# A change to a kernel

A Trainium2 kernel in Tile for eight cores. Each change is traced through the code before it is run; then its result is given, and at the end why.

## The inputs

From the reference program:

~~~python
kernel_name = 'mk_prb_d1_jaxref_r8_8b841f'
~~~

The reference program's inputs, by name, type and shape, before any split over the cores:

~~~text
L0_attn_x: bfloat16 [4, 1024, 128]
L0_attn_W_in: bfloat16 [128, 128]
L0_attn_Kx: bfloat16 [64, 1, 3]
L0_attn_Kz: bfloat16 [64, 1, 3]
L0_attn_W_xproj: bfloat16 [24, 64]
L0_attn_W_dt: bfloat16 [64, 8]
L0_attn_b_dt: bfloat16 [64]
L0_attn_A_log: bfloat16 [64, 8]
L0_attn_D: bfloat16 [64]
L0_attn_W_out: bfloat16 [128, 128]
L0_ffn_w12: bfloat16 [8, 512, 128]
L0_ffn_w3: bfloat16 [8, 128, 256]
L0_ffn_gate_w: bfloat16 [8, 128]
~~~

## The kernel

This version passes the check below.

~~~python
import ml_dtypes
import numpy as np
import concourse.bass as bass
from concourse import mybir
from concourse.libnrt import PhysicalAddress
from concourse.replica_groups import get_dma_mask_from_physical, logical_to_physical_core_id
A = mybir.ActivationFunctionType
OP = mybir.AluOpType
BF = mybir.dt.bfloat16
F32 = mybir.dt.float32
ALL = ("core_a", "core_b", "hbm")
LNEXP = "natural_log_exp_and_others"
SILU = "silu_and_others"
def input_shard_spec():
    return {
        "L0_attn_x": (("core_a", "core_b"), None, None),
        "L0_attn_W_dt": ("hbm", None),
        "L0_attn_b_dt": ("hbm",),
        "L0_attn_A_log": ("hbm", None),
        "L0_ffn_w12": (ALL, None, None),
        "L0_ffn_w3": (ALL, None, None),
    }
def _phys(arm, rank):
    return logical_to_physical_core_id(arm.logical - arm.logical % 8 + rank)
def _mask(arm, src, dst):
    return get_dma_mask_from_physical(_phys(arm, src), _phys(arm, dst))
def _consts():
    c = np.zeros((128, 128 + 64 + 256 + 256), np.float32)
    c[:, :128] = np.eye(128)
    for k in range(2):
        for p in range(128):
            c[p, 128 + 32 * k + 16 * k + p // 8] = -1.0
        for h in range(2):
            for ch in range(16):
                c[32 * h + 16 * k + ch, 192 + 128 * k + 8 * ch:192 + 128 * k + 8 * ch + 8] = 1.0
    c[:, 576:] = 1.0
    for h in range(2):
        for s in range(8):
            c[32 * h + s, 448 + s:576:8] = 1.0
    return c.astype(ml_dtypes.bfloat16)
ON_POOL = (3, 4, 5, 6, 7, 8, 9)
PRE = 4
POOL_GATES = (3, 4, 5, 6, 7)
def kernel(tc, ins, outs):
    nc = tc.nc
    E = mybir.EngineType
    x = ins["L0_attn_x"]
    out = outs[0]
    cscratch = nc.dram_tensor("cscratch", [64, 512], BF)
    cdram = nc.inline_tensor(_consts(), name="consts")
    with (
        tc.sbuf_pool(name="sb", bufs=1) as sb,
        tc.psum_pool(name="ps", bufs=1) as ps,
        tc.manual_schedule(engines={E.PE, E.Activation, E.DVE, E.Pool, E.SP}),
    ):
        def T(shape, dt, name):
            return sb.tile(shape, dt, name=name)
        def P(tag, shape, dt, name):
            return ps.tile(shape, dt, name=name, tag=tag, bufs={"m": 1, "h1": 2, "h2": 3, "po": 2}[tag])
        X = T([128, 4, 2, 128], BF, "X")
        Xo = T([128, 2, 2, 128], BF, "Xo")
        w12n = T([128, 2, 2, 128], BF, "w12n")
        w3n = T([128, 256], BF, "w3n")
        cst = T([128, 704], BF, "cst")
        win = T([128, 128], BF, "win")
        kk = T([128, 3], BF, "kk")
        wx0 = T([24, 64], BF, "wx0")
        al = T([128, 2], BF, "al")
        bdt = T([64, 1], BF, "bdt")
        wdtn = T([32, 8], BF, "wdtn")
        won = T([128, 128], BF, "won")
        dcb = T([128, 1], BF, "dcb")
        gwn = T([8, 128], BF, "gwn")
        ident = cst[:, :128]
        def xsrc(h):
            return x[0, 512 * h:512 * h + 512, :].rearrange("(b p j) d -> p b j d", p=128, j=2)
        nc.sync.dma_start(out=X[:, 0:2], in_=xsrc(0))
        nc.scalar.dma_start(out=X[:, 2:4], in_=xsrc(1))
        nc.sync.dma_start(out=w12n[:], in_=ins["L0_ffn_w12"][0].rearrange("(g p j) d -> p g j d", g=2, j=2))
        nc.scalar.dma_start(out=cst[:], in_=cdram[:])
        nc.sync.dma_start(out=w3n[:], in_=ins["L0_ffn_w3"][0])
        nc.scalar.dma_start(out=win[:], in_=ins["L0_attn_W_in"][:, :])
        nc.gpsimd.dma_start(out=kk[0:64, :], in_=ins["L0_attn_Kx"][:, 0, :])
        nc.gpsimd.dma_start(out=kk[64:128, :], in_=ins["L0_attn_Kz"][:, 0, :])
        nc.scalar.dma_start(out=wx0[:], in_=ins["L0_attn_W_xproj"][:, :])
        nc.gpsimd.dma_start(out=al[:], in_=ins["L0_attn_A_log"][:, :].flatten().rearrange("(k p) -> p k", k=2))
        nc.gpsimd.dma_start(out=gwn[:], in_=ins["L0_ffn_gate_w"][:, :])
        nc.gpsimd.dma_start(out=wdtn[:], in_=ins["L0_attn_W_dt"][:, :])
        pid = nc.partition_id(engines=[E.SP, E.DVE])
        half = pid % 2
        nc.sync.dma_start(
            out=Xo[:],
            in_=x[0, bass.ds(half * 512, 512), :].rearrange("(b p j) d -> p b j d", p=128, j=2),
        )
        nc.sync.dma_start(out=won[:], in_=ins["L0_attn_W_out"][:, :])
        nc.gpsimd.memset(dcb[:], 1.0)
        for h in range(2):
            nc.gpsimd.dma_start(out=bdt[32 * h:32 * h + 32, :], in_=ins["L0_attn_b_dt"][:].unsqueeze(1))
        nc.gpsimd.dma_start(out=dcb[0:64, :], in_=ins["L0_attn_D"][:].unsqueeze(1))
        nc.scalar.preload_act_table_set(LNEXP)
        eps = T([128, 1], F32, "eps")
        nc.vector.memset(eps[:], 1e-5)
        xnT = T([128, 1026], BF, "xnT")
        nc.vector.memset(xnT[:, 0:1], 0.0)
        nc.vector.memset(xnT[:, 1025:1026], 0.0)
        zeros = T([128, 512], BF, "zeros")
        nc.vector.memset(zeros[:], 0.0)
        def warm(dst, n):
            for _ in range(n):
                nc.tensor.matmul(dst, lhsT=zeros[:, :dst.shape[0]], rhs=zeros[:, :dst.shape[1]], start=True, stop=True,
                                 skip_group_check=True)
        wall = T([128, 8, 768], BF, "wall")
        ysend = T([32, 1024], BF, "ysend")
        yall = T([32, 2, 8, 512], BF, "yall")
        res = [T([128, 256], BF, f"res{b}") for b in range(2)]
        rall = [T([128, 8, 256], BF, f"rall{b}") for b in range(2)]
        with tc.collective(replica_groups=[list(range(8))],
                           shared_outs=[wall[:], yall[:], rall[0][:], rall[1][:]], sems=5) as cc:
            s_w, s_y0, s_y1, s_0, s_1 = cc.sems
            pwm = P("h2", [128, 512], F32, "pwm")
            warm(pwm[:], 5)
            pe1 = P("po", [128, 6, 128], BF, "pe1")
            for g in range(2):
                for j in range(2):
                    nc.tensor.transpose(pe1[:, 2 * g + j, :], w12n[:, g, j, :], ident)
            for j in range(2):
                nc.tensor.transpose(pe1[:, 4 + j, :], w3n[:, j::2], ident)
            warm(pwm[:], 2)
            st = T([128, 8, 6], F32, "st")
            rstd = T([128, 8], F32, "rstd")
            nb = T([128, 8], F32, "nb")
            m2 = T([128, 8], F32, "m2")
            d1 = T([128, 8], F32, "d1")
            q1 = T([128, 8], F32, "q1")
            lv = T([128, 8], F32, "lv")
            xn = T([128, 8, 128], BF, "xn")
            Xv = X[:].rearrange("p b j d -> p (b j) d")
            for i in range(8):
                nc.vector.bn_stats(st[:, i, :], Xv[:, i, :])
            nc.vector.tensor_tensor(d1[:], st[:, :, 1], st[:, :, 4], op=OP.subtract)
            nc.vector.tensor_tensor(q1[:], st[:, :, 2], st[:, :, 5], op=OP.add)
            nc.vector.tensor_tensor(d1[:], d1[:], d1[:], op=OP.mult)
            nc.vector.scalar_tensor_tensor(q1[:], d1[:], 32.0, q1[:], op0=OP.mult, op1=OP.add)
            nc.vector.tensor_tensor(m2[:], st[:, :, 1], st[:, :, 4], op=OP.add)
            a_abs = T([128, 2], F32, "a_abs")
            nc.scalar.activation(a_abs[:], al[:], A.Abs)
            a_e = T([128, 2], F32, "a_e")
            nc.scalar.activation(a_e[:], a_abs[:], A.Exp, scale=-1.0)
            a_l = T([128, 2], F32, "a_l")
            nc.scalar.activation(a_l[:], a_e[:], A.Ln, bias=1.0)
            nc.scalar.activation(lv[:], q1[:], A.Ln, scale=1.0 / 128, bias=eps[:])
            nc.scalar.activation(rstd[:], lv[:], A.Exp, scale=-0.5)
            wsend = T([128, 768], BF, "wsend")
            nc.scalar.activation(wsend[:], pe1[:].rearrange("p a b -> p (a b)"), A.Copy)
            inc = cc.remote_dma_broadcast_einops(wall[:], wsend[:], remote_sem=s_w, repeat="R p f -> S p R f")
            cc.wait_inc(s_w, inc, acquire=[wall[:]])
            nc.scalar.preload_act_table_set(SILU)
            wxr = T([24, 2, 2, 32], BF, "wxr")
            nc.vector.tensor_copy(wxr[:, :, 0, :], wx0[:, bass.ds(half * 32, 32)].unsqueeze(1).to_broadcast([24, 2, 32]))
            nc.vector.tensor_copy(wxr[:, :, 1, :], wx0[:, bass.ds(32 - half * 32, 32)].unsqueeze(1).to_broadcast([24, 2, 32]))
            pxw = P("m", [128, 24], BF, "pxw")
            nc.tensor.transpose(pxw[:], wxr[:].rearrange("r a b c -> r (a b c)"), cst[0:24, 0:24])
            pdt = P("h2", [8, 32], BF, "pdt")
            nc.tensor.transpose(pdt[:], wdtn[:], cst[0:32, 0:32])
            pgw = P("h2", [128, 8], BF, "pgw")
            nc.tensor.transpose(pgw[:], gwn[:], cst[0:8, 0:8])
            kf = T([128, 3], F32, "kf")
            nc.vector.tensor_copy(kf[:], kk[:])
            wk = T([128, 3, 128], BF, "wk")
            for k in range(3):
                nc.vector.tensor_scalar(wk[:, k, :], win[:], kf[:, k:k + 1], None, op0=OP.mult)
            nc.vector.scalar_tensor_tensor(nb[:], m2[:], -0.5, rstd[:], op0=OP.mult, op1=OP.mult)
            pw = P("po", [128, 3, 128], BF, "pw")
            for k in range(3):
                nc.tensor.transpose(pw[:, k, :], wk[:, k, :], ident)
            pr = P("h2", [128, 4, 128], BF, "pr")
            for i in range(4):
                nc.tensor.transpose(pr[:, i, :], Xo[:, i // 2, i % 2, :], ident)
            px = [P("h1", [128, 4, 128], BF, f"px{h}") for h in range(2)]
            wkR = T([128, 3, 64], BF, "wkR")
            wkT = T([128, 3, 128], BF, "wkT")
            def norm(eng, i):
                eng.tensor_scalar(xn[:, i, :], Xv[:, i, :], rstd[:, i:i + 1], nb[:, i:i + 1], op0=OP.mult, op1=OP.add)
            for i in (3, 7):
                norm(nc.gpsimd, i)
            for i in (0, 1, 2):
                norm(nc.vector, i)
            gwT = T([128, 8], BF, "gwT")
            nc.vector.tensor_copy(gwT[:], pgw[:])
            nc.vector.tensor_copy(wkR[:, :, 0:32], pw[:, :, bass.ds(half * 32, 32)])
            for i in (4, 5, 6):
                norm(nc.vector, i)
            nc.vector.tensor_copy(wkR[:, :, 32:64], pw[:, :, bass.ds(32 - half * 32, 32)])
            for i in range(8):
                nc.tensor.transpose(px[i // 4][:, i % 4, :], xn[:, i, :], ident)
            wdtT = T([8, 32], BF, "wdtT")
            nc.vector.tensor_copy(wdtT[:], pdt[:])
            wbc = T([128, 2, 16], BF, "wbc")
            nc.vector.tensor_copy(wbc[:], pxw[:, 8:24].unsqueeze(1).to_broadcast([128, 2, 16]))
            def xnT_out(h):
                return xnT[:, 1 + 512 * h:513 + 512 * h].rearrange("q (b p j) -> q b j p", b=2, j=2)
            nc.scalar.activation(xnT_out(0), px[0][:].rearrange("q (b j) p -> q b j p", b=2), A.Copy)
            xr = T([128, 4, 128], BF, "xr")
            nc.scalar.activation(xr[:], pr[:], A.Copy)
            nc.vector.tensor_copy(xnT_out(1), px[1][:].rearrange("q (b j) p -> q b j p", b=2))
            nc.scalar.activation(wkT[:], pw[:], A.Copy)
            bdf = T([64, 1], F32, "bdf")
            nc.gpsimd.tensor_copy(bdf[:], bdt[:])
            dcf = T([128, 1], F32, "dcf")
            nc.gpsimd.tensor_copy(dcf[:], dcb[:])
            pg = P("h2", [128, 5, 8], F32, "pg")
            nc.tensor.matmul(pg[:, 4, :], lhsT=cst[:, 576:704], rhs=gwT[:], start=True, stop=False, skip_group_check=True)
            pc = P("h1", [128, 512], F32, "pc")
            warm(pc[:], 3)
            for i in range(4):
                nc.tensor.matmul(pg[:, i, :], lhsT=xr[:, i, :], rhs=gwT[:], start=False, stop=(i == 3), skip_group_check=True)
            rsto = T([128, 4], F32, "rsto")
            nc.vector.tensor_copy(rsto[:], rstd[:, bass.ds(half * 4, 4)])
            mo = T([128, 4], F32, "mo")
            nc.vector.tensor_copy(mo[:], m2[:, bass.ds(half * 4, 4)])
            xnTo = T([128, 514], BF, "xnTo")
            nc.vector.tensor_copy(xnTo[:], xnT[:, bass.ds(half * 512, 514)])
            cor = T([128, 4, 8], F32, "cor")
            nc.vector.tensor_tensor(cor[:], pg[:, 4:5, :].to_broadcast([128, 4, 8]), mo[:].unsqueeze(2).to_broadcast([128, 4, 8]), op=OP.mult)
            sc = T([128, 4, 8], F32, "sc")
            nc.vector.scalar_tensor_tensor(sc[:], cor[:], -0.5, pg[:, 0:4, :], op0=OP.mult, op1=OP.add)
            top = T([128, 4, 8], F32, "top")
            for i in range(4):
                nc.vector.max(top[:, i, :], sc[:, i, :])
            mid = T([128, 4], F32, "mid")
            nc.vector.tensor_tensor(mid[:], top[:, :, 0], top[:, :, 1], op=OP.add)
            mk = T([128, 4, 8], F32, "mk")
            nc.vector.tensor_tensor(mk[:], sc[:], top[:, :, 1:2].to_broadcast([128, 4, 8]), op=OP.is_ge)
            th = T([128, 4, 8], F32, "th")
            nc.vector.scalar_tensor_tensor(th[:], mid[:].unsqueeze(2).to_broadcast([128, 4, 8]), -0.5, sc[:],
                                           op0=OP.mult, op1=OP.add)
            nc.vector.tensor_tensor(th[:], th[:], rsto[:].unsqueeze(2).to_broadcast([128, 4, 8]), op=OP.mult)
            for h in range(2):
                for k in range(3):
                    nc.tensor.matmul(pc[64 * h:64 * h + 64, :], lhsT=wkR[:, k, :], rhs=xnT[:, 512 * h + k:512 * h + k + 512],
                                     start=(k == 0), stop=(k == 2))
            xb = T([128, 512], BF, "xb")
            nc.scalar.activation(xb[:], pc[:], A.Silu)
            xe = T([128, 2, 1024], BF, "xe")
            for h in range(2):
                for k in range(2):
                    nc.sync.dma_start(
                        out=xe[:, k, 512 * h:512 * h + 512],
                        in_=xb[64 * h + 16 * k:64 * h + 16 * k + 16, :].unsqueeze(1).to_broadcast([16, 8, 512]))
            pmd = P("m", [128, 32], F32, "pmd")
            nc.tensor.matmul(pmd[:], lhsT=wxr[0:8].rearrange("r a b c -> r (a b c)"), rhs=wdtT[:], start=True, stop=True)
            wdt = T([128, 32], BF, "wdt")
            nc.vector.tensor_copy(wdt[:], pmd[:])
            nc.scalar.activation(th[:], th[:], A.Tanh)
            xF = T([128, 2, 2, 128], BF, "xF")
            nc.vector.tensor_copy(xF[:], xnTo[:, 1:513].rearrange("q (b p j) -> q b j p", b=2, j=2))
            gt = T([128, 4, 8], BF, "gt")
            nc.vector.scalar_tensor_tensor(gt[:], th[:], 1.0, mk[:], op0=OP.add, op1=OP.mult)
            pbc = P("po", [64, 512], F32, "pbc")
            warm(pbc[:], 2)
            for h in range(2):
                nc.tensor.matmul(pbc[32 * h:32 * h + 32, :], lhsT=wbc[64 * h:64 * h + 64].rearrange("q r n -> q (r n)"),
                                 rhs=xb[64 * h:64 * h + 64, :], start=True, stop=True)
            pgt = P("h1", [8, 4, 128], BF, "pgt")
            for i in range(4):
                nc.tensor.transpose(pgt[:, i, :], gt[:, i, :], ident)
            bct = T([64, 512], BF, "bct")
            nc.scalar.activation(bct[:], pbc[:], A.Tanh)
            nc.sync.dma_start(out=cscratch[:, :], in_=bct[:])
            gtT = T([8, 512], BF, "gtT")
            nc.vector.tensor_scalar(gtT[:], pgt[:].rearrange("e i p -> e (i p)"), 0.5, None, op0=OP.mult)
            gbc = T([128, 8, 512], BF, "gbc")
            for e in POOL_GATES:
                (nc.gpsimd if e < 6 else nc.sync).dma_start(out=gbc[:, e, :], in_=gtT[e:e + 1, :].unsqueeze(1).to_broadcast([1, 128, 512]))
            be = T([128, 1024], BF, "be")
            ce = T([128, 1024], BF, "ce")
            for n, dst in ((0, be), (8, ce)):
                for h in range(2):
                    nc.sync.dma_start(
                        out=dst[:, 512 * h:512 * h + 512],
                        in_=cscratch[32 * h + n:32 * h + n + 8, :].unsqueeze(0).to_broadcast([16, 8, 512]))
            xg = T([128, 8, 512], BF, "xg")
            xFf = xF[:].rearrange("q b j p -> q (b j p)")
            units = [(b, e) for b in range(2) for e in range(8)]
            hids, sl1s = {}, {}
            h1s, h2s = {}, {}
            def mm1(i, tag="h1"):
                b, e = units[i]
                h1s[i] = P(tag, [128, 2, 256], F32, "h1")
                for c in range(2):
                    nc.tensor.matmul(h1s[i][:, c, :], lhsT=wall[:, e, 128 * c:128 * c + 128],
                                     rhs=xF[:, b].rearrange("q j p -> q (j p)"), start=(c == 0), stop=(c == 1), skip_group_check=True)
            def mm2(i, fill=0):
                b, e = units[i]
                h2s[i] = P("h2", [128, 2, 256], F32, "h2")
                warm(h2s[i][:].rearrange("p c t -> p (c t)"), fill)
                for c in range(2):
                    nc.tensor.matmul(h2s[i][:, c, :], lhsT=wall[:, e, 256 + 128 * c:384 + 128 * c],
                                     rhs=xg[:, e, 256 * b:256 * b + 256], start=(c == 0), stop=(c == 1), skip_group_check=True)
            def silu(i):
                sl1s[i] = sb.tile([128, 2, 256], BF, name="sl1", tag="sl1", bufs=10)
                nc.scalar.activation(sl1s[i][:], h1s[i][:], A.Silu)
            def mult(i):
                hid = sb.tile([128, 2, 256], BF, name="hid", tag="hid", bufs=10)
                hids[i] = hid
                if i in ON_POOL:
                    h2c = sb.tile([128, 2, 256], BF, name="h2c", tag="h2c", bufs=6)
                    nc.scalar.activation(h2c[:], h2s[i][:], A.Copy)
                    nc.gpsimd.tensor_tensor(hid[:], h2c[:], sl1s[i][:], op=OP.mult)
                else:
                    nc.vector.tensor_tensor(hid[:], h2s[i][:], sl1s[i][:], op=OP.mult)
            def down(i):
                b, e = units[i]
                for j in range(2):
                    for c in range(2):
                        nc.tensor.matmul(po[b][:, j, :], lhsT=hids[i][:, c, 128 * j:128 * j + 128],
                                         rhs=wall[:, e, 512 + 128 * c:640 + 128 * c], start=False, stop=False, skip_group_check=True)
            def gate_psum(e):
                pgb = P("h2", [128, 512], F32, "pgb")
                nc.tensor.matmul(pgb[:], lhsT=cst[0:8, e:e + 1].to_broadcast([8, 128]), rhs=gtT[:], start=True, stop=True)
                nc.vector.tensor_tensor(xg[:, e, :], xFf, pgb[:], op=OP.mult)
            for i in range(2):
                mm1(i)
            mm1(2, "po")
            mm1(3, "m")
            for i in range(3):
                gate_psum(i)
            pd = P("po", [64, 512], F32, "pd")
            for h in range(2):
                nc.tensor.matmul(pd[32 * h:32 * h + 32, :], lhsT=wdt[64 * h:64 * h + 64, :], rhs=xb[64 * h:64 * h + 64, :],
                                 start=True, stop=True)
            for i in range(PRE):
                silu(i)
            for i in range(3):
                mm2(i)
            pwo = P("h1", [128, 128], BF, "pwo")
            nc.tensor.transpose(pwo[:], won[:], ident)
            pwy = P("m", [32, 2, 128], BF, "pwy")
            for h in range(2):
                nc.tensor.transpose(pwy[:, h, :], won[:, 32 * h:32 * h + 32], ident)
            nc.scalar.preload_act_table_set(LNEXP)
            na = T([128, 2], F32, "na")
            nc.vector.scalar_tensor_tensor(na[:], al[:], 0.0, a_l[:], op0=OP.max, op1=OP.add)
            nc.vector.tensor_scalar(na[:], na[:], 1e-4, -1.0, op0=OP.add, op1=OP.mult)
            q = T([128, 2, 1024], BF, "q")
            dec = T([128, 2, 1024], F32, "dec")
            u = T([128, 2, 1024], BF, "u")
            drv = T([128, 2, 1024], F32, "drv")
            ss = T([128, 2, 1024], BF, "ss")
            steps = [(0, 0), (1, 0), (0, 1), (1, 1)]
            et = T([64, 512], F32, "et")
            nc.scalar.activation(et[:], pd[:], A.Exp, bias=bdf[:])
            woD = T([128, 128], BF, "woD")
            nc.scalar.activation(woD[:], pwo[:], A.Copy, scale=dcf[:])
            woY = T([32, 2, 128], BF, "woY")
            nc.scalar.activation(woY[:], pwy[:], A.Copy)
            mult(0)
            mult(1)
            nc.vector.tensor_scalar(et[:], et[:], float(np.expm1(1e-4)), float(np.expm1(1.0)), op0=OP.max, op1=OP.min)
            delta = T([64, 512], BF, "delta")
            nc.scalar.activation(delta[:], et[:], A.Ln, bias=1.0)
            mult(2)
            for h in range(2):
                s = slice(512 * h, 512 * h + 512)
                nc.vector.tensor_tensor(u[:, :, s], xe[:, :, s], be[:, s].unsqueeze(1).to_broadcast([128, 2, 512]), op=OP.mult)
            for k, h in steps:
                s = slice(512 * h, 512 * h + 512)
                pq = P("h1", [128, 512], F32, "pq")
                nc.tensor.matmul(pq[:], lhsT=cst[32 * h:32 * h + 32, 192 + 128 * k:320 + 128 * k],
                                 rhs=delta[32 * h:32 * h + 32, :], start=True, stop=True)
                nc.scalar.activation(dec[:, k, s], pq[:], A.Exp, scale=na[:, k:k + 1])
            po = [P("po", [128, 2, 128], F32, f"po{b}") for b in range(2)]
            for b in range(2):
                nc.tensor.matmul(po[b][:].rearrange("p a d -> p (a d)"), lhsT=ident, rhs=Xo[:, b].rearrange("p j d -> p (j d)"),
                                 start=True, stop=False, skip_group_check=True)
            pz = P("m", [128, 512], F32, "pz")
            for k in range(3):
                nc.tensor.matmul(pz[:], lhsT=wkT[:, k, :], rhs=xnTo[:, k:k + 512], start=(k == 0), stop=(k == 2))
            nc.scalar.preload_act_table_set(SILU)
            def gate(e, eng):
                eng.tensor_tensor(xg[:, e, :], xFf, gbc[:, e, :], op=OP.mult)
            for e in POOL_GATES:
                gate(e, nc.gpsimd)
            def clamp(k, s):
                nc.vector.tensor_scalar(dec[:, k, s], dec[:, k, s], 1e-4, None, op0=OP.max)
            def drive(k, s):
                nc.vector.scalar_tensor_tensor(drv[:, k, s], dec[:, k, s], 1.0, u[:, k, s], op0=OP.subtract, op1=OP.mult)
            def scan(k, h):
                s = slice(512 * h, 512 * h + 512)
                init = 0.0 if h == 0 else ss[:, k, 511:512]
                nc.vector.tensor_tensor_scan(ss[:, k, s], dec[:, k, s], drv[:, k, s], init, op0=OP.mult, op1=OP.add)
            def outm(s):
                nc.vector.tensor_tensor(q[:, :, s], ss[:, :, s], ce[:, s].unsqueeze(1).to_broadcast([128, 2, 512]), op=OP.mult)
            lo, hi = slice(0, 512), slice(512, 1024)
            clamp(0, lo)
            drive(0, lo)
            clamp(1, lo)
            scan(0, 0)
            drive(1, lo)
            clamp(slice(0, 2), hi)
            scan(1, 0)
            drive(slice(0, 2), hi)
            outm(lo)
            scan(0, 1)
            scan(1, 1)
            outm(hi)
            pys = {}
            def y_sum(h):
                pys[h] = P("m", [32, 512], F32, "py")
                for k in range(2):
                    nc.tensor.matmul(pys[h][:], lhsT=cst[:, 128 + 32 * k:160 + 32 * k], rhs=q[:, k, 512 * h:512 * h + 512],
                                     start=(k == 0), stop=(k == 1))
            def y_send(h):
                nc.scalar.activation(ysend[:, 512 * h:512 * h + 512], pys[h][:], A.Copy)
                sem = (s_y0, s_y1)[h]
                inc = cc.remote_dma_broadcast_einops(yall[:, h], ysend[:, 512 * h:512 * h + 512], remote_sem=sem,
                                                     repeat="R c t -> S c R t")
                cc.wait_inc(sem, inc, acquire=[yall[:, h]])
            def start_po(b):
                for j in range(2):
                    nc.tensor.matmul(po[b][:, j, :], lhsT=xz[:, 256 * b + j:256 * b + 256:2], rhs=woD[:], start=False, stop=False,
                                     skip_group_check=True)
            yo = T([32, 2, 512], BF, "yo")
            def get_y():
                yf = yall[:].rearrange("c h r t -> c (h r t)")
                for h in range(2):
                    nc.vector.tensor_copy(yo[:, h, :], yf[:, bass.ds(half * 4096 + (pid // 2) * 1024 + h * 512, 512)])
            def y_mm(b):
                for j in range(2):
                    for h in range(2):
                        nc.tensor.matmul(po[b][:, j, :], lhsT=yo[:, h, 256 * b + j:256 * b + 256:2], rhs=woY[:, h, :],
                                         start=False, stop=False, skip_group_check=True)
            def finish(b):
                nc.scalar.activation(res[b][:], po[b][:].rearrange("p a d -> p (a d)"), A.Copy)
                sem = (s_0, s_1)[b]
                ov = out[:, :, :].rearrange("g (h b p j) d -> b p (g h) (j d)", h=2, b=2, j=2)
                for arm in tc.SwitchCoreId([E.Pool, E.SP], n=128):
                    r = arm.logical % 8
                    dst = PhysicalAddress.from_phys(_phys(arm, 0), node_id=arm.node_id_4)
                    cc.remote_dma(rall[b][:, r, :], res[b][:], remote_sem=sem, pid=dst.pnc, routing_id=dst.rid,
                                  dma_engine_mask=_mask(arm, r, 0))
                    if r == 0:
                        cc.wait_inc(sem, sum(_mask(arm, k, 0).bit_count() for k in range(8)), acquire=[rall[b][:]])
                        nc.sync.dma_start(out=ov[b], in_=rall[b][:])
            xz = T([128, 512], BF, "xz")
            nc.scalar.activation(xz[:], pz[:], A.Silu)
            def run(plan):
                calls = dict(s=silu, m=mult, a=mm1, b=mm2, d=down, Y=y_sum, S=y_send, F=finish)
                for op in plan.split():
                    if op == "P":
                        start_po(0)
                        start_po(1)
                    elif op == "G":
                        get_y()
                    elif op == "Z":
                        y_mm(0)
                        y_mm(1)
                    else:
                        calls[op[0]](int(op[1:]))
            mm1(4)
            mm1(5)
            for i in range(3, 6):
                mm2(i)
            for i in range(3):
                down(i)
            mult(3)
            run("s4 m4 a6 b6 s5 m5 a7 b7 P s6 m6 a8 b8 d3 s7 Y0 m7 a9 b9 d4 s8 S0 m8 a10 b10 d5 s9 m9 a11 b11 d6 s10 m10 "
                "a12 b12 d7 s11 m11 a13 b13 d8 s12 Y1 m12 a14 b14 d9 S1 s13 m13 a15 b15 d10 s14 G m14 d11 s15 m15 d12 Z F0 d13 d14 d15 F1")
~~~

## The check

Each version is built for the chip and then run in the instruction-level simulator with its race detector on. The run must end, and the outputs must be finite and agree with the reference within bounds. A version can fail by a data race, a semaphore race, a deadlock, NaN or inf, wrong values, a read of memory that it has not written, or a refusal by the build. The simulator fills memory that was never written with NaN and refuses most reads of bytes that still belong to an earlier tile. Tile gives a tile its slot at its first write; tiles of one tag take their slots in the order in which the code first writes them, while other ready work may be reordered; a deadlock over slots is found when the kernel is built. The race detector takes semaphore waits and drains, with what follows from them, as order. Queue order serves between TensorE's matmuls and transposes, except in the row-tile case below; on another engine it does not order a compute instruction's write after an earlier compute instruction's read, whatever the distance. It also counts as data races, when nothing orders them, two engines on one PSUM bank and 32-partition quadrant, reads included; two matmuls from different row tiles of one tiling mode into one bank and quadrant; and two Pool instructions in which different Q7 cores both read or both write the same 16 partitions, the cores being counted from each operand's start partition. A wait on an engine's compute instruction covers its earlier compute instructions. Most reads of SBUF or PSUM bytes last written under another tensor's name are refused, padding included.

## Change 1, to the kernel above

~~~diff
--- before.py
+++ after.py
@@ -267,6 +267,9 @@
             bct = T([64, 512], BF, "bct")
             nc.scalar.activation(bct[:], pbc[:], A.Tanh)
             nc.sync.dma_start(out=cscratch[:, :], in_=bct[:])
+            na = T([128, 2], F32, "na")
+            nc.vector.scalar_tensor_tensor(na[:], al[:], 0.0, a_l[:], op0=OP.max, op1=OP.add)
+            nc.vector.tensor_scalar(na[:], na[:], 1e-4, -1.0, op0=OP.add, op1=OP.mult)
             gtT = T([8, 512], BF, "gtT")
             nc.vector.tensor_scalar(gtT[:], pgt[:].rearrange("e i p -> e (i p)"), 0.5, None, op0=OP.mult)
             gbc = T([128, 8, 512], BF, "gbc")
@@ -321,10 +324,11 @@
                 nc.vector.tensor_tensor(xg[:, e, :], xFf, pgb[:], op=OP.mult)
             for i in range(2):
                 mm1(i)
+            gate_psum(0)
             mm1(2, "po")
+            gate_psum(1)
             mm1(3, "m")
-            for i in range(3):
-                gate_psum(i)
+            gate_psum(2)
             pd = P("po", [64, 512], F32, "pd")
             for h in range(2):
                 nc.tensor.matmul(pd[32 * h:32 * h + 32, :], lhsT=wdt[64 * h:64 * h + 64, :], rhs=xb[64 * h:64 * h + 64, :],
@@ -339,48 +343,44 @@
             for h in range(2):
                 nc.tensor.transpose(pwy[:, h, :], won[:, 32 * h:32 * h + 32], ident)
             nc.scalar.preload_act_table_set(LNEXP)
-            na = T([128, 2], F32, "na")
-            nc.vector.scalar_tensor_tensor(na[:], al[:], 0.0, a_l[:], op0=OP.max, op1=OP.add)
-            nc.vector.tensor_scalar(na[:], na[:], 1e-4, -1.0, op0=OP.add, op1=OP.mult)
             q = T([128, 2, 1024], BF, "q")
             dec = T([128, 2, 1024], F32, "dec")
             u = T([128, 2, 1024], BF, "u")
             drv = T([128, 2, 1024], F32, "drv")
             ss = T([128, 2, 1024], BF, "ss")
+            def gate(e, eng):
+                eng.tensor_tensor(xg[:, e, :], xFf, gbc[:, e, :], op=OP.mult)
+            for e in POOL_GATES:
+                gate(e, nc.gpsimd)
             steps = [(0, 0), (1, 0), (0, 1), (1, 1)]
             et = T([64, 512], F32, "et")
             nc.scalar.activation(et[:], pd[:], A.Exp, bias=bdf[:])
+            mult(0)
+            nc.vector.tensor_scalar(et[:], et[:], float(np.expm1(1e-4)), float(np.expm1(1.0)), op0=OP.max, op1=OP.min)
+            delta = T([64, 512], BF, "delta")
+            nc.scalar.activation(delta[:], et[:], A.Ln, bias=1.0)
+            mult(1)
+            mult(2)
+            for h in range(2):
+                s = slice(512 * h, 512 * h + 512)
+                nc.vector.tensor_tensor(u[:, :, s], xe[:, :, s], be[:, s].unsqueeze(1).to_broadcast([128, 2, 512]), op=OP.mult)
             woD = T([128, 128], BF, "woD")
             nc.scalar.activation(woD[:], pwo[:], A.Copy, scale=dcf[:])
             woY = T([32, 2, 128], BF, "woY")
             nc.scalar.activation(woY[:], pwy[:], A.Copy)
-            mult(0)
-            mult(1)
-            nc.vector.tensor_scalar(et[:], et[:], float(np.expm1(1e-4)), float(np.expm1(1.0)), op0=OP.max, op1=OP.min)
-            delta = T([64, 512], BF, "delta")
-            nc.scalar.activation(delta[:], et[:], A.Ln, bias=1.0)
-            mult(2)
-            for h in range(2):
-                s = slice(512 * h, 512 * h + 512)
-                nc.vector.tensor_tensor(u[:, :, s], xe[:, :, s], be[:, s].unsqueeze(1).to_broadcast([128, 2, 512]), op=OP.mult)
+            po = [P("po", [128, 2, 128], F32, f"po{b}") for b in range(2)]
+            for b in range(2):
+                nc.tensor.matmul(po[b][:].rearrange("p a d -> p (a d)"), lhsT=ident, rhs=Xo[:, b].rearrange("p j d -> p (j d)"),
+                                 start=True, stop=False, skip_group_check=True)
+            mm2(3)
             for k, h in steps:
                 s = slice(512 * h, 512 * h + 512)
                 pq = P("h1", [128, 512], F32, "pq")
                 nc.tensor.matmul(pq[:], lhsT=cst[32 * h:32 * h + 32, 192 + 128 * k:320 + 128 * k],
                                  rhs=delta[32 * h:32 * h + 32, :], start=True, stop=True)
                 nc.scalar.activation(dec[:, k, s], pq[:], A.Exp, scale=na[:, k:k + 1])
-            po = [P("po", [128, 2, 128], F32, f"po{b}") for b in range(2)]
-            for b in range(2):
-                nc.tensor.matmul(po[b][:].rearrange("p a d -> p (a d)"), lhsT=ident, rhs=Xo[:, b].rearrange("p j d -> p (j d)"),
-                                 start=True, stop=False, skip_group_check=True)
-            pz = P("m", [128, 512], F32, "pz")
-            for k in range(3):
-                nc.tensor.matmul(pz[:], lhsT=wkT[:, k, :], rhs=xnTo[:, k:k + 512], start=(k == 0), stop=(k == 2))
+            mult(3)
             nc.scalar.preload_act_table_set(SILU)
-            def gate(e, eng):
-                eng.tensor_tensor(xg[:, e, :], xFf, gbc[:, e, :], op=OP.mult)
-            for e in POOL_GATES:
-                gate(e, nc.gpsimd)
             def clamp(k, s):
                 nc.vector.tensor_scalar(dec[:, k, s], dec[:, k, s], 1e-4, None, op0=OP.max)
             def drive(k, s):
@@ -443,11 +443,15 @@
                         cc.wait_inc(sem, sum(_mask(arm, k, 0).bit_count() for k in range(8)), acquire=[rall[b][:]])
                         nc.sync.dma_start(out=ov[b], in_=rall[b][:])
             xz = T([128, 512], BF, "xz")
-            nc.scalar.activation(xz[:], pz[:], A.Silu)
             def run(plan):
                 calls = dict(s=silu, m=mult, a=mm1, b=mm2, d=down, Y=y_sum, S=y_send, F=finish)
                 for op in plan.split():
-                    if op == "P":
+                    if op == "X":
+                        pz = P("h1", [128, 512], F32, "pz")
+                        for k in range(3):
+                            nc.tensor.matmul(pz[:], lhsT=wkT[:, k, :], rhs=xnTo[:, k:k + 512], start=(k == 0), stop=(k == 2))
+                        nc.scalar.activation(xz[:], pz[:], A.Silu)
+                    elif op == "P":
                         start_po(0)
                         start_po(1)
                     elif op == "G":
@@ -459,10 +463,9 @@
                         calls[op[0]](int(op[1:]))
             mm1(4)
             mm1(5)
-            for i in range(3, 6):
-                mm2(i)
+            mm2(4)
+            mm2(5)
             for i in range(3):
                 down(i)
-            mult(3)
-            run("s4 m4 a6 b6 s5 m5 a7 b7 P s6 m6 a8 b8 d3 s7 Y0 m7 a9 b9 d4 s8 S0 m8 a10 b10 d5 s9 m9 a11 b11 d6 s10 m10 "
-                "a12 b12 d7 s11 m11 a13 b13 d8 s12 Y1 m12 a14 b14 d9 S1 s13 m13 a15 b15 d10 s14 G m14 d11 s15 m15 d12 Z F0 d13 d14 d15 F1")
+            run("s4 m4 a6 b6 s5 m5 a7 b7 d3 s6 m6 a8 b8 d4 s7 m7 a9 b9 Y0 d5 s8 m8 a10 b10 S0 d6 s9 m9 a11 b11 d7 s10 a12 b12 "
+                "s11 a13 d8 Y1 s12 a14 S1 d9 s13 X a15 P m10 b13 s14 m11 b14 s15 d10 m12 b15 d11 m13 d12 G m14 d13 Z F0 m15 d14 d15 F1")
~~~

### Trace

**Step 1. The hunks.**
- Hunk 1: the two DVE instructions that write `na` move up, to just before `gtT`.
- Hunk 2: `gate_psum(0..2)` (tag h2) are interleaved with `mm1(0..3)` (tags h1, h1, po, m).
- Hunk 3: the Pool gates move up. On ACT, `woD`/`woY` move after `delta`. `po[0]`, `po[1]` and a new early `mm2(3)` come before the `pq` loop, `mult(3)` comes after it, and the early `pz` (tag m) goes.
- Hunk 4: op `X` allocates `pz` in tag h1, accumulates it and writes `xz`.
- Hunk 5: `mm2(3)` and `mult(3)` leave the tail, and the plan is a new string.

**Step 2. `na`.** The question is whether its inputs exist at the new place. `al` comes from the Pool-queue DMA, and `a_l` is written by `nc.scalar.activation(a_l[:], a_e[:], A.Ln, bias=1.0)`; both stand far above. The only reader is `scale=na[:, k:k + 1]` in the `pq` loop, which is still below. The tile keeps one name and one allocation. The in-place second DVE instruction is a dependency that Tile semaphores. Closed by the `a_l` line.

**Step 3. Interleaved `gate_psum`.** PE order is now mm1(0), mm1(1), pgb0, mm1(2), pgb1, mm1(3), pgb2, pd.
- h1: `pc` is released by `xb`, `pgt` by `gtT`; `h1_0` and `h1_1` take those slots.
- po: `pw` is released by the `wkT` copy and `pbc` by the `bct` Tanh, so `h1_2` and `pd` fit.
- m: `pmd` is released by the `wdt` copy, so `h1_3` fits.
- h2 has three slots; `pr` was read by `xr`, `pg` by `cor` and `sc`, all above.

The pgb matmul needs `gtT`, which needs only `pgt`, earlier on PE. No instruction waits on something behind it.

**Step 4. Pool gates.** `gate` reads `gbc[:, e, :]`, filled by Pool-queue DMAs for 3, 4, 5 and SP DMAs for 6, 7, and `xFf` from DVE. Could Pool block the SP DMAs it waits for? SP before them holds the `xe` loads (need `xb`) and the `cscratch` store (needs `bct`), neither fed by a gate. The gates write `xg[:, 3..7]`, disjoint from DVE's 0..2. Operands are SBUF and start at partition 0, so each Q7 core keeps its own partitions. Every `e` has exactly one writer, and it precedes `mm2`.

**Step 5. ACT and DVE around `delta`.** ACT: silu 0..3, Exp `et`, Ln `delta`, `woD`, `woY`, four Exps, the `h2c` copy for `mult(3)`, SILU load. DVE: mult(0), clamp of `et`, mult(1), mult(2), `u`. Does Ln wait in a circle? It needs the clamp, behind mult(0), which needs `h2_0` and `sl1_0`; PE issues `mm2(0)` before `pwo`. No circle. Exp and Ln both lie under LNEXP; the Trainium skill's ScalarE page says cheap functions such as copy appear in every set, which covers the Copies.

**Step 6. `po` and `mm2(3)` before `pq`.** `po[0]` needs `h1_2` released (silu(2)), and `po[1]` needs `pd` released (Exp `et`); both are written above. `mm2(3)` takes the slot of `h2_0`, released by mult(0), and needs `xg[:, 3]` from Pool. `pwo` took the slot after silu(0); pq0 takes the slot after silu(1); pq1 needs `woD`. ACT reaches `woD` after Ln, and `woD` needs only `pwo` and `dcf`. pq2 and pq3 follow the Exps of pq0 and pq1. The two row-tile groups of `pq` (rows 0 and 32) that reuse one bank are separated by that ACT read. Nothing cycles. `po` tiles each own a bank; the skill's PSUM page says `start` clears bits over a whole bank, and that happens here once per tile, before any `down`.

**Step 7. h1 through the plan.** `h1_4`, `h1_5` follow pq2, pq3. First trip: a6 after s4. Middle: a11 after s9. Later: a12 after s10, a13 after s11, a14 after s12. At `X`, live are 13 and 14; s13 stands before, so `pz` fits. Then a15 finds `pz` released by the `xz` Silu inside `X`. Were it instead given the slot of `h1_14`, it would wait for s14, and ACT reaches s14 after s13 and `xz` with nothing needed from a15. Closed both ways.

**Step 8. h2 through the plan.** b4 and b5 use slots released by m1, m2. b6 needs m3's copy, now ahead of it. b7 needs m4, b9 needs m6, b12 needs m9: all earlier in the string. The end reads `m10 b13 s14 m11 b14 s15 d10 m12 b15`, so b13, b14, b15 follow m10, m11, m12. DVE runs m10 only after the scans; `outm(hi)` needs no PE work after `pq`. Every h2 release precedes its reuse.

**Step 9. Tags sl1, hid and m.** At s10, m0..m9 are issued. From s10 to s15 at most six `sl1` are live, below 10. At m10, d0..d9 are issued, so `hid` is nearly empty. Tag m: `h1_3` (silu 3), `pwy` (`woY`), py0 at Y0, py1 at Y1; S0 lies between Y0 and Y1.

**Step 10. Is any operation lost?** a4..a15, b3..b15, s4..s15, m3..m15 and d0..d15 each occur once. `X` precedes `P`, and `P` precedes `Z`. F0 needs units 0..7: d7 stands after `m9 a11 b11`, long before. `po[0]` also has both halves of `P` and `Z` by then. F1 follows d15. Each m precedes its d: d13 after m13, d15 after m15.

**Step 11. `X` itself.** `wkT` and `xnTo` are singly allocated tiles written once above and still held. `pz` is [128, 512] F32, one full bank. `start=(k == 0)` begins a fresh group there. Silu runs under the SILU load placed before the plan. `xz` is written in full before `start_po` reads it with stride 2. `pz` is local to `run`, and `P` remains the outer function.

**Step 12. Sends and `G`.** S0 and S1 keep their order and their own semaphores; `get_y` comes after both. S1 needs py1, which needs `q` from DVE work ahead of `G`; `G` sits after m13, and none of the sends depends on m14 or m15, so no core waits on a peer held at `G`. The engine that issues the remote broadcast is not printed; the S0, S1, F0, F1 order is unchanged in any case.

**Step 13. Weighing.** No fault was followed to a failure. The riskiest new access is `pz` in tag h1 between a14 and a15; it is closed by `s13` before `X` and by the `xz` Silu inside it. The next riskiest is `mm2(3)` ahead of `pq`, closed by `mult(0)` and the Pool gates above it. The forecast is that the version will pass.

Verdict before the run: it passes the check (chance of passing: 87 in 100).

### Result

The version passed the check.

## Why change 1 passed

A near version deadlocked:

~~~text
concourse.bass_interp.DeadlockException: Deadlock detected!
Tile py_548 (needed by I-549, InstMatmult from kernel.py::411) is waiting for a slot of tag 'm' of pool 'ps' (bufs=1); all of that tag's slots are held by pz_488.
If the tiles on a line above must be live at the same time, raise bufs= for their tag or give some of them another tag.
Core 0, ins I-550, InstMatmult from kernel.py::411 deadlocked waiting for instruction I-549, InstMatmult from kernel.py::411 to start in instruction I-550
Core 0, ins I-551, InstMatmult from kernel.py::319 deadlocked waiting for instruction I-550, InstMatmult from kernel.py::411 to start in instruction I-551
[cut]
~~~

From that version to this one:

~~~diff
--- before.py
+++ after.py
@@ -349,4 +349,8 @@
             drv = T([128, 2, 1024], F32, "drv")
             ss = T([128, 2, 1024], BF, "ss")
+            def gate(e, eng):
+                eng.tensor_tensor(xg[:, e, :], xFf, gbc[:, e, :], op=OP.mult)
+            for e in POOL_GATES:
+                gate(e, nc.gpsimd)
             steps = [(0, 0), (1, 0), (0, 1), (1, 1)]
             et = T([64, 512], F32, "et")
@@ -376,8 +380,4 @@
                                  rhs=delta[32 * h:32 * h + 32, :], start=True, stop=True)
                 nc.scalar.activation(dec[:, k, s], pq[:], A.Exp, scale=na[:, k:k + 1])
-            def gate(e, eng):
-                eng.tensor_tensor(xg[:, e, :], xFf, gbc[:, e, :], op=OP.mult)
-            for e in POOL_GATES:
-                gate(e, nc.gpsimd)
             mult(3)
             nc.scalar.preload_act_table_set(SILU)
@@ -448,4 +448,7 @@
                 for op in plan.split():
                     if op == "X":
+                        pz = P("h1", [128, 512], F32, "pz")
+                        for k in range(3):
+                            nc.tensor.matmul(pz[:], lhsT=wkT[:, k, :], rhs=xnTo[:, k:k + 512], start=(k == 0), stop=(k == 2))
                         nc.scalar.activation(xz[:], pz[:], A.Silu)
                     elif op == "P":
@@ -465,7 +468,4 @@
             for i in range(3):
                 down(i)
-            pz = P("m", [128, 512], F32, "pz")
-            for k in range(3):
-                nc.tensor.matmul(pz[:], lhsT=wkT[:, k, :], rhs=xnTo[:, k:k + 512], start=(k == 0), stop=(k == 2))
             run("s4 m4 a6 b6 s5 m5 a7 b7 d3 s6 m6 a8 b8 d4 s7 m7 a9 b9 Y0 d5 s8 m8 a10 b10 S0 d6 s9 m9 a11 b11 d7 s10 a12 b12 "
-                "s11 a13 d8 Y1 s12 a14 S1 d9 s13 a15 X P m10 b13 s14 m11 b14 s15 d10 m12 b15 d11 m13 d12 G m14 d13 Z F0 m15 d14 d15 F1")
+                "s11 a13 d8 Y1 s12 a14 S1 d9 s13 X a15 P m10 b13 s14 m11 b14 s15 d10 m12 b15 d11 m13 d12 G m14 d13 Z F0 m15 d14 d15 F1")
~~~

The rule comes from the near version's message and the code. Tag `m` has `bufs=1`, a tile holds its slot until its readers are done, and ACT runs its work in the order written.

In the near version `pz = P("m", ...)` and its matmuls stood before `run(...)`, but its only reader, `nc.scalar.activation(xz[:], pz[:], A.Silu)`, came at op `X`, after `Y0 … S0 … Y1 … S1`. `py` at `Y0` needs the slot that `pz_488` holds, as the message says. On ACT the copy of `py` at `S0` stands ahead of the Silu that would free it. That gives a circle: `py` waits for `pz`, `pz` for the Silu, the Silu for `S0`, and `S0` for `py`. The S0 link is read from the plan, since the output is cut.

Here `X` allocates `pz` in tag `h1`, fills it and reads it at once, so at the `Y` steps tag `m` holds only `py`, and `S0` empties it before `Y1`.

The diff's other hunks move the Pool gates, which has no part in that circle. They mend a second fault, which the message does not report: in the near version `mm2(3)` was written ahead of `gate(3)`, the only writer of `xg[:, 3, :]`, so it would have read memory not yet written. Step 4 checks this order when it says that each writer precedes `mm2`.

The order `s13 X a15` carries as much. `h1` has two slots, and at `X` unit 13 has been read while 14 has not. With `a15` ahead of `X`, both slots would be held by 14 and 15, whose reads `s14` and `s15` follow the Silu on ACT: another circle (not run).

On a chip. No chip run of this version is shown, and a pass in the simulator leaves that open.

The trace in hindsight. The forecast was right, and step 7 decided it: "s13 stands before, so `pz` fits". Step 9 supplied the other half by listing tag m as `h1_3`, `pwy`, py0 and py1 with S0 between. The recounted plan agrees: `h1` reuse at a6, a11 and a12 to a14, and every a, b, s, m and d once.

Step 12 is too wide where it says "none of the sends depends on m14 or m15", if F1 is counted among them: F1's send carries `res[1]`, which needs d14 and d15, hence both mults. S0 and S1 do not, so its conclusion stands.

The same step left open which engine issues the broadcast. The pass settles that this order builds and runs in the simulator.

To carry over. When a PSUM tile changes pool tag or its reader moves within a plan, count the tag's slots at its first write and check that the read freeing each slot comes, on its engine, before anything that waits for that slot.
